# A change to a kernel

A Trainium2 kernel in raw Bass. Each change is traced through the code before it is run; then its result is given, and at the end why.

## The inputs

From the reference program:

~~~python
kernel_name = 'mk_adaln_d1_jaxref_r4_e1a56e'
~~~

The reference program's inputs, by name, type and shape:

~~~text
L0_attn_x: float32 [4, 2048, 256]
L0_attn_w_qkv: float32 [256, 768]
L0_attn_w_proj: float32 [256, 256]
L0_attn_b_proj: float32 [256]
L0_ffn_gate_w: float32 [8, 256]
L0_ffn_w_gate: float32 [8, 256, 352]
L0_ffn_w_up: float32 [8, 256, 352]
L0_ffn_w_down: float32 [8, 352, 256]
L0_ffn_sw_gate: float32 [256, 704]
L0_ffn_sw_up: float32 [256, 704]
L0_ffn_sw_down: float32 [704, 256]
L0_c: float32 [4, 256]
L0_wmod: float32 [256, 1536]
~~~

## The kernel

This version passes the check below. Parts that the changes do not touch are left out, as marked.

~~~python
from contextlib import ExitStack
import numpy as np
import concourse.bass as bass
from concourse import mybir
F32 = mybir.dt.float32
BF16 = mybir.dt.bfloat16
U32 = mybir.dt.uint32
ALU = mybir.AluOpType
ACT = mybir.ActivationFunctionType
AX = mybir.AxisListType
ds = bass.ds
P = 128
B, S, D = 4, 2048, 256
DC = D // P
H, HD = 16, 16
HALF = HD // 2
ST = 512
TPS = ST // P
SPB = S // ST
NT = S // P
HG = 4
GROUPS = B * H // HG
GPB = H // HG
# ... lines 24 to 27 left out
E, F, FS = 8, 352, 704
EPS = 1e-5
# ... lines 30 to 37 left out
TOPK = 2
NST = B * SPB
REGION = B * S + ST
# ... lines 41 to 49 left out
def block_kernel(nc, x, w_qkv, w_proj, b_proj, gate_w, w_gate, w_up, w_down, sw_gate, sw_up, sw_down,
# ... lines 51 to 65 left out
    o_dram = nc.dram_tensor("attn_out", (GROUPS * S, HG * HD), F32, kind="Internal").ap()
    x1_dram = nc.dram_tensor("x_mid", (B * S, D), F32, kind="Internal").ap()
    h2_dram = nc.dram_tensor("h2_t", (B * SPB * P, DC * ST), F32, kind="Internal").ap()
    rows_dram = nc.dram_tensor("expert_rows", (E * REGION, D), F32, kind="Internal").ap()
    made_dram = nc.dram_tensor("expert_made", (NB * ST, D), F32, kind="Internal").ap()
    with ExitStack() as whole:
        def keep(name, shape, dt):
            return whole.enter_context(nc.sbuf_tensor(name, shape, dt))
        C = dict(
            ident=keep("ident", [P, P], F32), ident_b=keep("ident_b", [P, P], BF16),
# ... lines 76 to 91 left out
def stand_alone(eng, held):
    eng.sem_inc(held, 1)
def setup_stage(nc, C, ident_dram, cond, wmod, gate_w):
    with ExitStack() as ctx:
        def sb(name, shape, dt=F32):
            return ctx.enter_context(nc.sbuf_tensor(name, shape, dt))
        def sem(name):
            return ctx.enter_context(nc.semaphore(name))
# ... lines 100 to 121 left out
        ident, ident_b, mod_t = C["ident"], C["ident_b"], C["mod_t"]
# ... lines 123 to 125 left out
        def _(sp):
            sp.dma_start(c_row[:, :], cond).then_inc(loaded, 16)
            sp.dma_start(ident[:, :], ident_dram).then_inc(loaded, 16)
# ... lines 129 to 131 left out
        def _(act):
            act.wait_ge(loaded, 16 * loads)
            act.activation(c_exp[:, :], c_row[:, :], ACT.Exp, scale=-1.0).then_inc(exp_done, 1)
        @block.vector
        def _(v):
            v.wait_ge(exp_done, 1)
            v.tensor_scalar(c_den[:, :], c_exp[:, :], 1.0, None, ALU.add).then_inc(dve, 1)
# ... lines 139 to 147 left out
            v.tensor_copy(c_rep[:, :, :], c_t[:, :, :].rearrange("p c b -> p (c b)").unsqueeze(2)
                          .to_broadcast([P, DC * B, P])).then_inc(c_t_done, 1)
# ... lines 150 to 168 left out
            v.tensor_copy(C["sb"][:, :, :], ps_g[:, :, 0, :])
# ... lines 170 to 194 left out
def qkv_stage(nc, C, x_flat, w_qkv, cos_dram, sin_dram, qk_dram, v_dram):
    QK = 2 * D
    QC = QK // P
    NST = B * SPB
    with ExitStack() as ctx:
        def sb(name, shape, dt=F32):
            return ctx.enter_context(nc.sbuf_tensor(name, shape, dt))
        def ps(name, shape, dt=F32):
            return ctx.enter_context(nc.psum_tensor(name, shape, dt))
        def sem(name):
            return ctx.enter_context(nc.semaphore(name))
        ident, mod_t = C["ident"], C["mod_t"]
# ... lines 207 to 209 left out
        x_in = sb("x_in", [P, 2, TPS, D])
        stats = sb("stats", [P, TPS, 6])
        mv = sb("mv", [P, TPS, 2])
        var = sb("var", [P, TPS])
        rstd = sb("rstd", [P, TPS])
        power = sb("power", [P, TPS])
# ... lines 216 to 227 left out
        held = sem("p1_held")
# ... lines 229 to 232 left out
        stat_done = sem("p1_stat")
        dve_own = sem("p1_dve_own")
        pool_own = sem("p1_pool_own")
        rstd_done = sem("p1_rstd")
# ... lines 237 to 243 left out
        turned = sem("p1_turned")
# ... lines 245 to 253 left out
        def _(sp):
            def load(u, slot, turn):
                sp.wait_ge(x_read, u + 1)
                sp.dma_start(x_in[:, slot, :, :], x_flat[ds(u * ST, ST), :].rearrange("(t p) d -> p t d", p=P)) \
                    .then_inc(x_loaded[slot], 16)
            def body(b, last_batch):
                for s in range(SPB):
# ... lines 261 to 265 left out
                    for hg in range(GPB):
                        row = b * (GPB * S) + (hg * S + s * ST)
# ... lines 268 to 289 left out
            for slot in range(2):
                sp.wait_ge(qk_stored[slot], 16 * QK_DMAS * (NST // 2 + 1))
                sp.wait_ge(v_stored[slot], 16 * V_DMAS * (NST // 2 + 1))
        @block.gpsimd
        def _(pool):
            pool.memset(v_out[:, :, :, :, :].rearrange("p a t h w -> p (a t h w)"), 0.0).then_inc(pool_own, 1)
            pool.wait_ge(pool_own, 1)
            pool.memset(v_out[:, :, :, :, HD:HD + 1].rearrange("p a t h w -> p (a t h) w"), 1.0).then_inc(const_init, 1)
            pool.memset(power[:, :], -0.5).then_inc(pool_own, 1)
            pool.wait_ge(pool_own, 2)
            pool.sem_inc(sum_done, 2)
            pool.sem_inc(part3, 2)
            def rstds(u):
                pool.wait_ge(stat_done, u + 1)
                stand_alone(pool, held)
                pool.tensor_scalar(var[:, :], mv[:, :, 1], EPS, None, ALU.add).then_inc(pool_own, 1)
                pool.wait_ge(pool_own, u + 3)
                pool.tensor_tensor(rstd[:, :], var[:, :], power[:, :], ALU.pow).then_inc(rstd_done, 1)
            def add(u, t):
                n = u * TPS + t
                pool.wait_ge(rope_done, n + 1 + 2)
                pool.wait_ge(turned, n + 1)
                pool.tensor_tensor(qk[:, t % 2, :], rot_c[:, t % 2, :], rot_s[:, t % 2, :], ALU.add).then_inc(sum_done, 1)
            def third(u, t, slot):
                pool.wait_ge(part2, u * TPS + (t + 1))
                pool.tensor_tensor(parts[:, slot, 2, :, t * P:(t + 1) * P], rest[:, t % 2, :, :],
                                   parts[:, slot, 1, :, t * P:(t + 1) * P], ALU.subtract).then_inc(part3, 1)
            def body(b, last_batch):
                for s in range(SPB):
                    u = b * SPB + s
                    add(u, 0)
                    if not (last_batch and s == SPB - 1):
                        rstds(u + 1)
                    add(u, 1)
                    third(u, 0, s % 2)
                    add(u, 2)
                    third(u, 1, s % 2)
                    add(u, 3)
                    third(u, 2, s % 2)
                    third(u, 3, s % 2)
# ... lines 330 to 334 left out
        def _(v):
# ... lines 336 to 338 left out
            def stat(u, slot, turn):
                v.wait_ge(x_loaded[slot], turn * 16)
# ... lines 341 to 347 left out
                last.then_inc(stat_done, 1)
            def normalise(u, slot):
                v.wait_ge(rstd_done, u + 1)
                for t in range(TPS):
                    ins = v.tensor_scalar(xn[:, slot, t, :], x_in[:, slot, t, :], mv[:, t, 0:1], rstd[:, t:t + 1],
                                          ALU.subtract, ALU.mult)
                    ins.then_inc(xn_done, 1)
                v.wait_ge(xn_done, (u + 1) * TPS)
                v.sem_inc(x_read, 1)
# ... lines 357 to 370 left out
            def leave(u, t, slot):
# ... lines 372 to 374 left out
                v.tensor_tensor(rest[:, t % 2, :, :], ps_x[:, t % 2, :, :],
                                parts[:, slot, 0, :, t * P:(t + 1) * P], ALU.subtract).then_inc(rest_done, 1)
            def body(b, last_batch):
                for s in range(SPB):
                    u = b * SPB + s
                    more = not (last_batch and s == SPB - 1)
                    turn = b * 2 + ((s + 1) // 2 + 1)
# ... lines 382 to 400 left out
        def _(act):
# ... lines 402 to 410 left out
            def take_v(u, t, slot, turn):
                if t == 0:
                    act.wait_ge(v_stored[slot], turn * (16 * V_DMAS))
                act.wait_ge(qk_done, u * TPS + (t + 1))
                act.activation(v_out[:, slot, t, :, 0:HD],
                               ps_v[:, t % 2, 0:D].rearrange("p (h d) -> p h d", d=HD), ACT.Copy).then_inc(v_done, 1)
            def first(u, t, slot, turn):
                if t == 0:
                    act.wait_ge(qk_stored[slot], turn * (16 * QK_DMAS))
                act.wait_ge(turned, u * TPS + (t + 1 + 2))
# ... lines 421 to 426 left out
            def body(b, last_batch):
                for s in range(SPB):
                    u, slot = b * SPB + s, s % 2
                    turn = b * 2 + (s // 2 + 1)
# ... lines 431 to 450 left out
        def _(pe):
            pe.sem_inc(turned, 2)
# ... lines 453 to 473 left out
            def turn_qk(u, t):
# ... lines 475 to 479 left out
                last.then_inc(turned, 1)
            def body(b, last_batch):
                for s in range(SPB):
                    u = b * SPB + s
                    products(u, 0, s % 2)
                    products(u, 1, s % 2)
                    turn_qk(u, 0)
                    products(u, 2, s % 2)
                    turn_qk(u, 1)
                    products(u, 3, s % 2)
                    if not (last_batch and s == SPB - 1):
                        turn_h(u + 1, (s + 1) % 2)
                    turn_qk(u, 2)
                    turn_qk(u, 3)
# ... lines 494 to 498 left out
def attention_stage(nc, C, qk_dram, v_dram, o_dram):
    MROWS = 2
    NQ = SPB
# ... lines 502 to 520 left out
    with ExitStack() as ctx:
        def sb(name, shape, dt=F32):
            return ctx.enter_context(nc.sbuf_tensor(name, shape, dt))
        def ps(name, shape, dt=F32):
            return ctx.enter_context(nc.psum_tensor(name, shape, dt))
        def sem(name):
            return ctx.enter_context(nc.semaphore(name))
        ident, ident_b = C["ident"], C["ident_b"]
# ... lines 529 to 539 left out
        o_t = sb("o_t", [P, 2, ST])
# ... lines 541 to 544 left out
        ps_o = ps("ps_o", [P, ST])
        ps_t = ps("ps_t", [P, TPS, P])
        held = sem("p2_held")
        init = sem("p2_init")
        pool_own = sem("p2_pool_own")
# ... lines 550 to 556 left out
        max_own = sem("p2_max_own")
# ... lines 558 to 567 left out
        def _(sp):
# ... lines 569 to 587 left out
            def store_o(g, k):
                sp.wait_ge(o_done, g * NQ + (k + 1 + 1))
                row = g * S + (NQ - 1 - k) * ST
# ... lines 591 to 593 left out
            def body(it, par, loads, maxima):
                g = it * 2 + par
                store_max(g, par, 1)
                for k in range(NQ):
                    if k == 2 and maxima:
                        store_max(g + 1, 1 - par, 0)
                    if loads:
                        sp.wait_ge(scored, g * STEPS + 2 * (LAST_OF[k] + 1))
                        load_region(g + 2, par, NQ - 1 - k)
                    store_o(g, k)
                if loads:
                    sp.wait_ge(pv_done, g * NPOS + (NPOS + PSLOTS))
                    load_v(g + 2, par)
# ... lines 607 to 621 left out
        def _(pool):
            pool.memset(mask_qk[:, :], 0.0).then_inc(pool_own, 1)
            pool.memset(mask_kq[:, :], 0.0).then_inc(pool_own, 1)
            pool.memset(piece_rest[:, :, :].rearrange("p n k -> p (n k)"), LOWEST).then_inc(init, 1)
            pool.wait_ge(pool_own, 2)
# ... lines 627 to 633 left out
        def _(act):
            act.sem_inc(exp_done, 2)
            act.sem_inc(o_copied, 1)
            def copy_o(g, k):
                act.wait_ge(pv_done, g * NPOS + (LAST_OF[k] + 1 + PSLOTS))
                act.wait_ge(o_turned, g * NQ + (k + 1))
                act.activation(o_t[:, k % 2, :], ps_o[:, :], ACT.Copy).then_inc(o_copied, 1)
            with act.Fori(0, GROUPS) as g:
                for u, (qt, kc) in enumerate(POSITIONS):
                    j = max(0, kc - TPS * qt)
                    for pair in range(2):
# ... lines 645 to 647 left out
                        act.activation(probs[:, u % PSLOTS, 2 * pair:2 * pair + 2, j * P:ST],
                                       ps_s[:, pair, :, j * P:ST], ACT.Exp, scale=SCALE).then_inc(exp_done, 1)
# ... lines 650 to 653 left out
        def _(v):
# ... lines 655 to 657 left out
            def piece(gm, what, count):
# ... lines 659 to 663 left out
                v.tensor_reduce(dst, ps_m[:, count_slot[0], 0:w], AX.X, ALU.max).then_inc(m_taken, 1)
            count_slot = [0]
            def negate(gm, l, count):
                v.wait_ge(m_taken, count + 2)
                v.tensor_reduce(nmax[l][:, :], (piece_late, piece_rest)[l][:, :, :], AX.X, ALU.max, negate=True) \
                    .then_inc(max_own, 1)
            def cut(gm, l, count, slot):
# ... lines 671 to 674 left out
                v.tensor_tensor(low[0:n, l, :], ps_m[0:n, slot, 0:P], top[0:n, l, :], ALU.subtract).then_inc(max_cut, 1)
# ... lines 676 to 701 left out
            def body(it, par, maxima):
                g = it * 2 + par
                base = g * NITEM + (NITEM - 1)
                stored = ((max_in[par][0], (it + 1) * (16 * MAX_DMAS)),
                          (max_in[1 - par][1], (it + 1) * (16 * MAX_DMAS)))
                for u in range(NPOS):
                    for i in items_at(u):
                        if maxima or i == 0:
                            item(g + 1, i, base, stored)
                    if u - 3 in LAST_OF:
                        divide(g, LAST_OF.index(u - 3))
                if maxima:
                    negate(g + 1, 1, base + NITEM)
                divide(g, NQ - 1)
# ... lines 716 to 724 left out
        def _(pe):
# ... lines 726 to 728 left out
            def item(gm, i, base, slot, turn):
# ... lines 730 to 732 left out
                if isinstance(what, str):
                    l = 1 if what == "turn rest" else 0
                    pe.wait_ge(max_own, (gm - l) * 2 + (l + 1))
                    stand_alone(pe, held)
                    pe.transpose(ps_m[0:COUNT[l][0], bank, 0:P], nmax[l][:, :], ident[:, :]).then_inc(m_done, 1)
                    return
                kt, qi, h = what
                if i == 1 or ITEMS[i - 1][0] != kt:
                    pe.wait_ge(qk_in[slot][kt], turn * (16 * LOADS))
# ... lines 742 to 763 left out
            def values(g, u, slot, pair):
# ... lines 765 to 769 left out
                for h in (2 * pair, 2 * pair + 1):
                    last = pe.matmul(ps_o[h * VW:(h + 1) * VW, j * P:ST], vs[:, slot, kc, h * VW:(h + 1) * VW],
# ... lines 772 to 775 left out
            def turn_o(g, k):
                pe.wait_ge(o_copied, g * NQ + (k + 1 + 1))
                pe.wait_ge(o_done, g * NQ + (k + 1))
                for t in range(TPS):
                    last = pe.transpose(ps_t[:, t, :], o_t[:, k % 2, t * P:(t + 1) * P], ident[:, :])
                last.then_inc(o_turned, 1)
            def body(it, par, maxima):
# ... lines 783 to 785 left out
                for u, (qt, kc) in enumerate(POSITIONS):
# ... lines 787 to 792 left out
                    for step in range(4):
                        if step < 2:
                            scores(g, u, par, step)
                        elif u > 0:
                            values(g, u - 1, par, step - 2)
                        for i in todo[len(todo) * step // 4:len(todo) * (step + 1) // 4]:
# ... lines 799 to 804 left out
            for i in range(1, NITEM):
                item(0, i, -1, 0, 1)
            with pe.Fori(0, GROUPS // 2 - 1) as it:
                body(it, 0, True)
                body(it, 1, True)
            body(GROUPS // 2 - 1, 0, True)
# ... lines 811 to 816 stand in the diff
        def ps(name, shape, dt=F32):
            return ctx.enter_context(nc.psum_tensor(name, shape, dt))
        def sem(name):
            return ctx.enter_context(nc.semaphore(name))
        ident, ga, gate_t, sb_row, cb_row = (C[k] for k in ("ident", "ga", "gate_t", "sb", "cb"))
        count = C["count"]
        wp = sb("wp", [P, DC, D])
        bp = sb("bp", [P, D])
        bga = sb("bga", [P, B, D])
        iota = sb("iota", [P, TPS, E])
        o_in = sb("o_in", [P, 2, TPS, D])
        x_in = sb("x_in3", [P, 2, TPS, D])
        o_t = sb("o_t3", [P, 2, DC, ST])
        y = sb("y", [P, 2, TPS, D])
        xb = sb("xb", [P, 2, TPS, D])
        x1 = sb("x1", [P, 2, TPS, D])
        stats = sb("stats3", [P, TPS, 6])
        mv = sb("mv3", [P, TPS, 2])
        var = sb("var3", [P, TPS])
        power = sb("power3", [P, TPS])
# ... lines 837 to 843 stand in the diff
        ex = sb("ex", [P, TPS, E])
        z = sb("z", [P, TPS])
        rz = sb("rz", [P, TPS])
        sc = sb("sc", [P, TPS, E])
        best = sb("best", [P, TPS, 8])
        which = sb("which", [P, TPS, 8], U32)
# ... lines 850 to 853 left out
        hit = sb("hit", [P, TOPK, TPS, E])
        chosen = sb("chosen", [P, TPS, E], BF16)
        strict = sb("strict", [P, P], BF16)
        ones = sb("ones", [P, P], BF16)
        place = sb("place", [P, TPS, E])
        placed = sb("placed", [P, TOPK, TPS, E])
        rank = sb("rank", [P, TOPK, TPS])
        totals = sb("totals", [P, E])
        at_f = sb("at_f", [P, TOPK, TPS])
        at = sb("at", [P, 2, TOPK * TPS], U32)
        ps_o = ps("ps_o3", [P, DC, ST])
        ps_p = ps("ps_p", [P, TPS, D])
        ps_h = ps("ps_h", [P, DC, ST])
        ps_l = ps("ps_l", [P, 1, TPS, E])
        ps_rank = ps("ps_rank", [P, TPS + 1, E])
        ps_r, ps_all = ps_rank[:, 0:TPS, :], ps_rank[:, TPS, :]
        held = sem("p3_held")
        consts = sem("p3_consts")
        in_done = [sem(f"p3_in{i}") for i in range(2)]
        o_read = sem("p3_o_read")
        xb_done = sem("p3_xb")
        ot_done = sem("p3_ot")
        ot_read = sem("p3_ot_read")
        y_done = sem("p3_y")
        x1_done = sem("p3_x1")
        x1_read = sem("p3_x1_read")
        dve_own = sem("p3_dve_own")
        stat_done = sem("p3_stat")
        pool_own = sem("p3_pool_own")
        rstd_done = sem("p3_rstd")
        turned = sem("p3_turned")
        h2_done = sem("p3_h2")
# ... lines 886 to 891 stand in the diff
        rows_done = sem("p3_rows")
        chosen_done = sem("p3_chosen")
        ranked = sem("p3_ranked")
        late_own = sem("p3_late_own")
        at_done = sem("p3_at")
        scattered = sem("p3_scattered")
        rows_out = sem("p3_rows_out")
# ... lines 899 to 905 stand in the diff
        def _(sp):
# ... lines 907 to 942 stand in the diff
        @block.gpsimd
        def _(pool):
            pool.memset(power[:, :], -0.5).then_inc(pool_own, 1)
            pool.wait_ge(pool_own, 1)
            pool.wait_ge(consts, 48)
            for b in range(B):
                last = pool.tensor_tensor(bga[:, b, :], ga[:, b, :], bp[:, :], ALU.mult)
# ... lines 950 to 1026 stand in the diff
            v.sem_inc(x1_read, 2)
            v.sem_inc(at_done, 1)
# ... lines 1029 to 1039 stand in the diff
                last.then_inc(dve_own, 1)
                v.wait_ge(dve_own, u + 1)
                stand_alone(v, held)
# ... lines 1043 to 1048 stand in the diff
                                           ALU.subtract, ALU.mult)
                last.then_inc(x1_read, 1)
                v.wait_ge(x1_read, u + 1 + 2)
                v.tensor_tensor(scaled[:, :, :], xn[:, :, :], cb_row[:, ds(b, 1), :].to_broadcast([P, TPS, D]),
# ... lines 1053 to 1059 stand in the diff
                def step(ins):
                    n[0] += 1
                    ins.then_inc(late_own, 1)
                    v.wait_ge(late_own, u * LATE + n[0])
                v.wait_ge(ranked, u + 1)
                v.tensor_copy(totals[:, :], ps_all[:, :])
                step(v.tensor_tensor(place[:, :, :], ps_r, count[:, :].unsqueeze(1).to_broadcast([P, TPS, E]), ALU.add))
                for i in range(TOPK):
                    last = v.tensor_tensor(placed[:, i, :, :], hit[:, i, :, :], place[:, :, :], ALU.mult)
                step(last)
                v.tensor_tensor(count[:, :], totals[:, :], count[:, :], ALU.add)
                step(v.tensor_reduce(rank[:, :, :], placed[:, :, :, :], AX.X, ALU.add))
                v.tensor_copy(C["rank"][:, ds(u * TOPK, TOPK), :], rank[:, :, :])
                v.tensor_copy(C["which"][:, ds(u * TOPK, TOPK), :],
                              which_f[:, :, 0:TOPK].rearrange("p t i -> p i t"))
                step(v.scalar_tensor_tensor(at_f[:, :, :], which_f[:, :, 0:TOPK].rearrange("p t i -> p i t"),
                                            float(REGION), rank[:, :, :], ALU.mult, ALU.add))
# ... lines 1077 to 1091 stand in the diff
                step(v.tensor_tensor(sc[:, :, :], ex[:, :, :], wide(rz[:, :]), ALU.mult))
                stand_alone(v, held)
                for t in range(TPS):
                    last = v.max(best[:, t, :], sc[:, t, :])
                step(last)
                stand_alone(v, held)
                for t in range(TPS):
                    last = v.max_index(which[:, t, :], best[:, t, :], sc[:, t, :])
                step(last)
                step(v.tensor_copy(which_f[:, :, :], which[:, :, :]))
                step(v.tensor_tensor(s2[:, :], best[:, :, 0], best[:, :, 1], ALU.add))
                step(v.tensor_scalar(s2[:, :], s2[:, :], 1e-20, None, ALU.add))
                step(v.reciprocal(r2[:, :], s2[:, :]))
                v.scalar_tensor_tensor(w2[:, :, :], best[:, :, 0:2], ROUTE_SCALE, wide(r2[:, :], 2), ALU.mult, ALU.mult)
                for i in range(TOPK):
                    last = v.tensor_tensor(hit[:, i, :, :], iota[:, :, :], wide(which_f[:, :, i]), ALU.is_equal)
                step(last)
# ... lines 1109 to 1130 stand in the diff
            pe.sem_inc(ot_read, 1)
            def front(u, slot, turn):
                pe.wait_ge(in_done[slot], turn * (16 * IN_DMAS))
                pe.wait_ge(ot_done, u * DC + DC)
                for c in range(DC):
                    for t in range(TPS):
                        last = pe.transpose(ps_o[:, c, t * P:(t + 1) * P], o_in[:, slot, t, c * P:(c + 1) * P], ident[:, :])
                last.then_inc(o_read, 1)
                pe.wait_ge(ot_done, u * DC + (DC + 2))
                pe.wait_ge(y_done, u + 1)
                for t in range(TPS):
                    for c in range(DC):
# ... lines 1143 to 1154 stand in the diff
                    for c in range(DC):
                        last = pe.matmul(ps_l[:, 0, t, :], h2[:, slot, c, t * P:(t + 1) * P], gate_t[:, c, :],
                                         start=(c == 0), stop=(c == DC - 1))
                last.then_inc(logits, 1)
            def ranks(u):
                pe.wait_ge(chosen_done, u + 1)
                pe.wait_ge(at_done, u + 1)
                for t in range(TPS + 1):
                    terms = [(ones, before) for before in range(t)] + ([(strict, t)] if t < TPS else [])
                    for i, (lhs, tile) in enumerate(terms):
# ... lines 1165 to 1186 stand in the diff
    full = F // P
    WDMAS = 2 * DC + 2
    with ExitStack() as ctx:
        def sb(name, shape, dt=F32):
            return ctx.enter_context(nc.sbuf_tensor(name, shape, dt))
        def ps(name, shape, dt=F32):
            return ctx.enter_context(nc.psum_tensor(name, shape, dt))
        def sem(name):
            return ctx.enter_context(nc.semaphore(name))
        ident, count = C["ident"], C["count"]
# ... lines 1197 to 1207 left out
        plan = sb("plan", [P, 2, NB], U32)
        pad_f = sb("pad_f", [P, E])
        pad_at = sb("pad_at", [P, E], U32)
        mine = sb("mine", [P, NST * TOPK * TPS, E])
        made_f = sb("made_f", [P, NST * TOPK * TPS])
# ... lines 1213 to 1230 left out
        x_in = [sem(f"p4_x_in{i}") for i in range(2)]
# ... lines 1232 to 1242 left out
        def _(sp):
# ... lines 1244 to 1248 left out
            for e in range(E):
                row = sp.value_load(pad_at[0:1, e:e + 1], min_val=0, max_val=E * REGION - ST)
                sp.dma_start(rows_dram[ds(row, ST), :].rearrange("(t p) d -> p t d", p=P), zeros[:, :, :]) \
# ... lines 1252 to 1254 left out
            def load(j, slot, reused):
                row = sp.value_load(plan[0:1, 0, ds(j, 1)], min_val=0, max_val=E * REGION - ST)
                e = sp.value_load(plan[0:1, 1, ds(j, 1)], min_val=0, max_val=E - 1)
# ... lines 1258 to 1269 left out
                sp.dma_start(x_r[:, slot, :, :], rows_dram[ds(row, ST), :].rearrange("(t p) d -> p t d", p=P)) \
                    .then_inc(x_in[slot], 16)
            def body(it, slots, last):
                for slot in slots:
                    j = it * 2 + slot
                    if not last:
                        load(j + 1, 1 - slot, True)
                    sp.wait_ge(made_done, j + 2)
                    sp.dma_start(made_dram[ds(j * ST, ST), :].rearrange("(t p) d -> p t d", p=P), made[:, slot, :, :]) \
                        .then_inc(made_stored[slot], 16)
# ... lines 1280 to 1290 left out
        def _(act):
            act.sem_inc(silu_done, 2)
            act.sem_inc(xt_done, DC)
            def copy_x(j, slot):
                for c in range(DC):
                    act.wait_ge(x_turned, j * DC + (c + 1 + DC))
                    act.activation(x_t[:, slot, c, :], ps_x[:, c, :], ACT.Copy).then_inc(xt_done, 1)
            def body(it, slots, last):
                for slot in slots:
                    j = it * 2 + slot
                    for i, (f, m) in enumerate(CHUNKS):
                        half = (slot + i) % 2
                        act.wait_ge(gu_done, j * NC + (i + 1))
                        act.wait_ge(hid_done, j * NC + (i + 1))
                        act.activation(act_g[0:m, half, :], ps_g[0:m, half, :], ACT.Silu).then_inc(silu_done, 1)
                        if i == 1 and not last:
                            copy_x(j + 1, 1 - slot)
# ... lines 1308 to 1312 left out
        def _(v):
# ... lines 1314 to 1316 left out
            def step(ins):
                n[0] += 1
                ins.then_inc(step_done, 1)
                v.wait_ge(step_done, n[0])
# ... lines 1321 to 1353 left out
            def body(it, slots):
                for slot in slots:
                    j = it * 2 + slot
                    for i, (f, m) in enumerate(CHUNKS):
                        half = (slot + i) % 2
                        v.wait_ge(silu_done, j * NC + (i + 1 + 2))
                        v.wait_ge(down_done, j * NC + (i + 1))
                        v.tensor_tensor(hid[0:m, i, :], act_g[0:m, half, :], ps_u[0:m, half, :], ALU.mult) \
                            .then_inc(hid_done, 1)
                    v.wait_ge(down_done, j * NC + 2 * NC)
                    v.wait_ge(made_stored[slot], it * 16 + 16)
                    v.tensor_copy(made[:, slot, :, :], ps_d[:, :, :]).then_inc(made_done, 1)
# ... lines 1366 to 1369 left out
        def _(pe):
            pe.sem_inc(x_turned, DC)
            pe.sem_inc(down_done, NC)
            def turn(j, slot, turn_no):
                pe.wait_ge(x_in[slot], turn_no * 16)
# ... lines 1375 to 1401 left out
            def body(it, slots, last):
                for slot in slots:
                    j = it * 2 + slot
                    for i in range(NC):
                        up(j, i, slot, it + 1)
                        if i > 0:
                            down(j, i - 1, slot)
                        if i == 1 and not last:
                            turn(j + 1, 1 - slot, it + (1 + slot))
                    down(j, NC - 1, slot)
# ... lines 1412 to 1415 left out
def shared_stage(nc, C, h2_dram, x1_dram, made_dram, sw_gate, sw_up, sw_down, out_flat):
# ... lines 1417 to 1421 left out
    with ExitStack() as ctx:
        def sb(name, shape, dt=F32):
            return ctx.enter_context(nc.sbuf_tensor(name, shape, dt))
        def ps(name, shape, dt=F32):
            return ctx.enter_context(nc.psum_tensor(name, shape, dt))
        def sem(name):
            return ctx.enter_context(nc.semaphore(name))
# ... lines 1429 to 1432 left out
        h2 = sb("h2_5", [P, 2, DC, ST])
        x1 = sb("x1_5", [P, 2, TPS, D])
# ... lines 1435 to 1448 left out
        held = sem("p5_held")
        w_in = sem("p5_weights")
        in_done = [sem(f"p5_in{i}") for i in range(2)]
# ... lines 1452 to 1469 left out
        def _(sp):
# ... lines 1471 to 1474 left out
            def load(u, slot):
                sp.wait_ge(h2_read, u + 1)
                sp.wait_ge(out_done, u + 1)
                sp.dma_start(h2[:, slot, :, :].rearrange("p c t -> p (c t)"), h2_dram[ds(u * P, P), :]) \
                    .then_inc(in_done[slot], 16)
                sp.dma_start(x1[:, slot, :, :], x1_dram[ds(u * ST, ST), :].rearrange("(t p) d -> p t d", p=P)) \
                    .then_inc(in_done[slot], 16)
            def body(it, last):
                for slot in range(2):
                    u = it * 2 + slot
                    if not (last and slot):
                        load(u + 1, 1 - slot)
                    sp.wait_ge(out_done, u + 1 + 2)
                    sp.dma_start(out_flat[ds(u * ST, ST), :].rearrange("(t p) d -> p t d", p=P), y_out[:, :, :]) \
                        .then_inc(stored, 16)
# ... lines 1490 to 1494 left out
            sp.wait_ge(stored, 16 * (NST + 1))
        @block.gpsimd
        def _(pool):
            pool.sem_inc(out_done, 2)
            def gather(u, slot):
                pool.wait_ge(got_used, u + 1)
                stand_alone(pool, held)
                pool.tensor_copy(at_now[:, slot, :].rearrange("p (i t) -> p i t", i=TOPK),
                                 made_at[:, ds(u * TOPK, TOPK), :]).then_inc(at_copied, 1)
# ... lines 1504 to 1509 left out
            def body(it, last):
                for slot in range(2):
                    u = it * 2 + slot
                    if not (last and slot):
                        gather(u + 1, 1 - slot)
                    pool.wait_ge(in_done[slot], it * 32 + 32)
                    pool.wait_ge(gated_done, u + 1 + 1)
                    pool.wait_ge(stored, u * 16 + 16)
                    pool.tensor_tensor(y_out[:, :, :], gated[:, :, :], x1[:, slot, :, :], ALU.add).then_inc(out_done, 1)
# ... lines 1519 to 1533 left out
        def _(v):
# ... lines 1535 to 1550 left out
            with v.Fori(0, NST // 2) as it:
# ... lines 1552 to 1554 left out
                v.tensor_copy(gb_now[:, :], gb[:, ds(it, 1), :].rearrange("p o d -> p (o d)")).then_inc(now, 1)
                v.wait_ge(now, it + 1)
                for slot in range(2):
# ... lines 1558 to 1568 left out
                    v.tensor_tensor(total[:, :, :], ps_d[:, slot, :, :], mix[:, :, :], ALU.add).then_inc(summed, 1)
# ... lines 1570 to 1574 left out
        def _(pe):
# ... lines 1576 to 1599 left out
            with pe.Fori(0, NST // 2) as it:
                for slot in range(2):
                    u = it * 2 + slot
                    pe.wait_ge(in_done[slot], it * 32 + 32)
# ... lines 1604 to 1625 left out
~~~

## The check

Each version is built for the chip and then run in the instruction-level simulator with its race detector on. The run must end, and the outputs must be finite and agree with the reference within bounds. A version can fail by a data race, a semaphore race, a deadlock, NaN or inf, wrong values, a read of memory that it has not written, or a refusal by the build. The simulator fills memory that was never written with NaN and refuses most reads of bytes that still belong to an earlier tile. The race detector takes semaphore waits and drains, with what follows from them, as order. Queue order serves between TensorE's matmuls and transposes, except in the row-tile case below; on another engine it does not order a compute instruction's write after an earlier compute instruction's read, whatever the distance. It also counts as data races, when nothing orders them, two engines on one PSUM bank and 32-partition quadrant, reads included; two matmuls from different row tiles of one tiling mode into one bank and quadrant; and two Pool instructions in which different Q7 cores both read or both write the same 16 partitions, the cores being counted from each operand's start partition. A wait on an engine's compute instruction covers its earlier compute instructions. Most reads of SBUF or PSUM bytes last written under another tensor's name are refused, padding included.

## Change 1, to the kernel above

~~~diff
--- before.py
+++ after.py
@@ -811,6 +811,18 @@
             body(GROUPS // 2 - 1, 1, False)
 def middle_stage(nc, C, o_dram, x_flat, w_proj, b_proj, iota_dram, x1_dram, h2_dram,
                  rows_dram):
+    FIRST, LAST = -3, NST
+    RSLOTS = 4
+    def steps_of(run, engine):
+        def within(u):
+            return lambda k: 0 <= u + k < NST
+        for u in range(FIRST, SPB):
+            run(u // SPB, u % SPB, within(u))
+        with engine.Fori(1, B - 1) as b:
+            for s in range(SPB):
+                run(b, s, lambda k: True)
+        for u in range((B - 1) * SPB, LAST + 1):
+            run(u // SPB, u % SPB, within(u))
     with ExitStack() as ctx:
         def sb(name, shape, dt=F32):
             return ctx.enter_context(nc.sbuf_tensor(name, shape, dt))
@@ -837,7 +849,7 @@
         rstd = sb("rstd3", [P, TPS])
         xn = sb("xn3", [P, TPS, D])
         scaled = sb("scaled", [P, TPS, D])
-        rows = sb("rows", [P, 2, TPS, D])
+        rows = sb("rows", [P, RSLOTS, TPS, D])
         h2 = sb("h2", [P, 2, DC, ST])
         lg = sb("lg", [P, TPS, E])
         lmax = sb("lmax", [P, TPS])
@@ -886,6 +898,7 @@
         logits = sem("p3_logits")
         lmax_done = sem("p3_lmax")
         ex_done = sem("p3_ex")
+        max_own = sem("p3_max")
         route = sem("p3_route")
         init = sem("p3_init")
         scale_done = sem("p3_scale")
@@ -899,7 +912,7 @@
         x1_stored = [sem(f"p3_x1_stored{i}") for i in range(2)]
         h2_stored = [sem(f"p3_h2_stored{i}") for i in range(2)]
         IN_DMAS = 1 + GPB
-        ROUTE = 12
+        ROUTE = 11
         LATE = 4
         block = ctx.enter_context(nc.Block())
         @block.sync
@@ -907,36 +920,31 @@
             sp.dma_start(wp[:, :, :], w_proj.rearrange("(c p) n -> p c n", p=P)).then_inc(consts, 16)
             sp.dma_start(bp[:, :], b_proj.rearrange("(o d) -> o d", o=1).to_broadcast([P, D])).then_inc(consts, 16)
             sp.dma_start(iota[:, :, :], iota_dram).then_inc(consts, 16)
-            def load(u, slot, row):
+            def load(u, slot, b, part):
                 sp.wait_ge(o_read, u + 1)
                 sp.wait_ge(xb_done, u + 1)
                 for hg in range(GPB):
                     sp.dma_start(o_in[:, slot, :, hg * HG * HD:(hg + 1) * HG * HD],
-                                 o_dram[ds(row + hg * S, ST), :].rearrange("(t p) d -> p t d", p=P)) \
-                        .then_inc(in_done[slot], 16)
+                                 o_dram[ds(b * (GPB * S) + (hg * S + part * ST), ST), :]
+                                 .rearrange("(t p) d -> p t d", p=P)).then_inc(in_done[slot], 16)
                 sp.dma_start(x_in[:, slot, :, :], x_flat[ds(u * ST, ST), :].rearrange("(t p) d -> p t d", p=P)) \
                     .then_inc(in_done[slot], 16)
-            def store(u, slot):
-                sp.wait_ge(x1_done, u + 1)
-                sp.dma_start(x1_dram[ds(u * ST, ST), :].rearrange("(t p) d -> p t d", p=P), x1[:, slot, :, :]) \
-                    .then_inc(x1_stored[slot], 16)
-                sp.wait_ge(h2_done, u * DC + (DC + 2))
-                sp.dma_start(h2_dram[ds(u * P, P), :], h2[:, slot, :, :].rearrange("p c t -> p (c t)")) \
-                    .then_inc(h2_stored[slot], 16)
-            def body(b, last_batch):
-                for s in range(SPB):
-                    u = b * SPB + s
-                    if not (last_batch and s == SPB - 1):
-                        row = b * (GPB * S) + (GPB * S if s == SPB - 1 else (s + 1) * ST)
-                        load(u + 1, (s + 1) % 2, row)
-                    store(u, s % 2)
+            def run(b, s, has):
+                u = b * SPB + s
+                if has(3):
+                    load(u + 3, (s + 1) % 2, b + (s + 3) // SPB, (s + 3) % SPB)
+                if has(2):
+                    sp.wait_ge(x1_done, u + 3)
+                    sp.dma_start(x1_dram[ds((u + 2) * ST, ST), :].rearrange("(t p) d -> p t d", p=P), x1[:, s % 2, :, :]) \
+                        .then_inc(x1_stored[s % 2], 16)
+                if has(1):
+                    sp.wait_ge(h2_done, u * DC + (2 * DC + 2))
+                    sp.dma_start(h2_dram[ds((u + 1) * P, P), :], h2[:, (s + 1) % 2, :, :].rearrange("p c t -> p (c t)")) \
+                        .then_inc(h2_stored[(s + 1) % 2], 16)
             for slot in range(2):
                 sp.sem_inc(x1_stored[slot], 16)
                 sp.sem_inc(h2_stored[slot], 16)
-            load(0, 0, 0)
-            with sp.Fori(0, B - 1) as b:
-                body(b, False)
-            body(B - 1, True)
+            steps_of(run, sp)
             for slot in range(2):
                 sp.wait_ge(x1_stored[slot], 16 * (NST // 2 + 1))
                 sp.wait_ge(h2_stored[slot], 16 * (NST // 2 + 1))
@@ -950,77 +958,67 @@
             last.then_inc(pool_own, 1)
             pool.wait_ge(pool_own, 2)
             pool.sem_inc(xb_done, 2)
-            pool.sem_inc(rows_out, 2)
+            pool.sem_inc(rows_out, RSLOTS)
             pool.memset(count[:, :], 0.0).then_inc(init, 1)
             pool.memset(ones[:, :], 1.0).then_inc(init, 1)
             pool.memset(strict[:, :], 1.0).then_inc(init, 1)
             pool.wait_ge(init, 3)
             pool.affine_select(out=strict[:, :], in_=strict[:, :], compare_op=ALU.is_ge, fill=0.0, base=-1,
                                pattern=[[1, P]], channel_multiplier=-1).then_inc(init, 1)
-            def scatter(u, slot):
+            def scatter(u, slot, rslot):
                 pool.wait_ge(at_done, u + 2)
                 stand_alone(pool, held)
                 for j in range(TOPK * TPS):
                     pool.indirect_dma_start(rows_dram, bass.IndirectOffsetOnAxis(at[:, slot, j:j + 1], 0),
-                                            rows[:, slot, j % TPS, :], None).then_inc(scattered, 16)
+                                            rows[:, rslot, j % TPS, :], None).then_inc(scattered, 16)
                 pool.wait_ge(scattered, u * (16 * TOPK * TPS) + 16 * TOPK * TPS)
                 pool.sem_inc(rows_out, 1)
-            def front(u, slot, turn, b):
-                pool.wait_ge(in_done[slot], turn * (16 * IN_DMAS))
-                stand_alone(pool, held)
-                pool.tensor_tensor(xb[:, slot, :, :], x_in[:, slot, :, :], bga[:, ds(b, 1), :].to_broadcast([P, TPS, D]),
-                                   ALU.add).then_inc(xb_done, 1)
-                pool.wait_ge(xb_done, u + 1 + 2)
-                pool.wait_ge(y_done, u + 1 + 1)
-                pool.wait_ge(x1_stored[slot], turn * 16)
-                pool.wait_ge(x1_read, u + 1)
-                pool.tensor_tensor(x1[:, slot, :, :], y[:, slot, :, :], xb[:, slot, :, :], ALU.add).then_inc(x1_done, 1)
-            def back(u, slot):
-                pool.wait_ge(stat_done, u + 1)
-                stand_alone(pool, held)
-                pool.tensor_scalar(var[:, :], mv[:, :, 1], EPS, None, ALU.add).then_inc(pool_own, 1)
-                pool.wait_ge(pool_own, u + 3)
-                pool.tensor_tensor(rstd[:, :], var[:, :], power[:, :], ALU.pow).then_inc(rstd_done, 1)
-            def body(b, first_batch, last_batch):
-                for s in range(SPB):
-                    u = b * SPB + s
-                    if not (last_batch and s == SPB - 1):
-                        front(u + 1, (s + 1) % 2, b * 2 + ((s + 1) // 2 + 1), b + 1 if s == SPB - 1 else b)
-                    back(u, s % 2)
-                    if not (first_batch and s == 0):
-                        scatter(u - 1, (s + 1) % 2)
-            front(0, 0, 1, 0)
-            body(0, True, False)
-            with pool.Fori(1, B - 1) as b:
-                body(b, False, False)
-            body(B - 1, False, True)
-            scatter(NST - 1, (NST - 1) % 2)
+            def run(b, s, has):
+                u = b * SPB + s
+                slot = s % 2
+                turn = b * 2 + (s // 2 + 2)
+                if has(2):
+                    pool.wait_ge(in_done[slot], turn * (16 * IN_DMAS))
+                    stand_alone(pool, held)
+                    pool.tensor_tensor(xb[:, slot, :, :], x_in[:, slot, :, :],
+                                       bga[:, ds(b + (s + 2) // SPB, 1), :].to_broadcast([P, TPS, D]), ALU.add) \
+                        .then_inc(xb_done, 1)
+                if has(1):
+                    pool.wait_ge(stat_done, u + 2)
+                    stand_alone(pool, held)
+                    pool.tensor_scalar(var[:, :], mv[:, :, 1], EPS, None, ALU.add).then_inc(pool_own, 1)
+                    pool.wait_ge(pool_own, u + 4)
+                    pool.tensor_tensor(rstd[:, :], var[:, :], power[:, :], ALU.pow).then_inc(rstd_done, 1)
+                if has(2):
+                    pool.wait_ge(xb_done, u + 3 + 2)
+                    pool.wait_ge(y_done, u + 3 + 1)
+                    pool.wait_ge(x1_stored[slot], turn * 16)
+                    pool.wait_ge(x1_read, u + 3)
+                    pool.tensor_tensor(x1[:, slot, :, :], y[:, slot, :, :], xb[:, slot, :, :], ALU.add) \
+                        .then_inc(x1_done, 1)
+                if has(-1):
+                    scatter(u - 1, (s - 1) % 2, (s - 1) % RSLOTS)
+            steps_of(run, pool)
         @block.scalar
         def _(act):
             act.sem_inc(ot_done, 2)
             act.sem_inc(h2_done, 2)
-            def front(u, slot):
-                act.wait_ge(ot_read, u + 1)
-                act.wait_ge(o_read, u + 1 + 2)
-                for c in range(DC):
-                    act.activation(o_t[:, slot, c, :], ps_o[:, c, :], ACT.Copy).then_inc(ot_done, 1)
-            def back(u, slot, turn):
-                act.wait_ge(h2_stored[slot], turn * 16)
-                for c in range(DC):
-                    act.wait_ge(turned, u * DC + (c + 1))
-                    act.activation(h2[:, slot, c, :], ps_h[:, c, :], ACT.Copy).then_inc(h2_done, 1)
-                act.wait_ge(lmax_done, u + 1)
-                act.activation(ex[:, :, :], lg[:, :, :], ACT.Exp).then_inc(ex_done, 1)
-            def body(b, last_batch):
-                for s in range(SPB):
-                    u = b * SPB + s
-                    if not (last_batch and s == SPB - 1):
-                        front(u + 1, (s + 1) % 2)
-                    back(u, s % 2, b * 2 + (s // 2 + 1))
-            front(0, 0)
-            with act.Fori(0, B - 1) as b:
-                body(b, False)
-            body(B - 1, True)
+            def run(b, s, has):
+                u = b * SPB + s
+                if has(2):
+                    act.wait_ge(ot_read, u + 3)
+                    act.wait_ge(o_read, u + 3 + 2)
+                    for c in range(DC):
+                        act.activation(o_t[:, s % 2, c, :], ps_o[:, c, :], ACT.Copy).then_inc(ot_done, 1)
+                if has(0):
+                    act.wait_ge(lmax_done, u + 1)
+                    act.activation(ex[:, :, :], lg[:, :, :], ACT.Exp).then_inc(ex_done, 1)
+                if has(1):
+                    act.wait_ge(h2_stored[(s + 1) % 2], b * 32 + (16 * ((s + 1) // 2) + 16))
+                    for c in range(DC):
+                        act.wait_ge(turned, u * DC + (c + 1 + DC))
+                        act.activation(h2[:, (s + 1) % 2, c, :], ps_h[:, c, :], ACT.Copy).then_inc(h2_done, 1)
+            steps_of(run, act)
         @block.vector
         def _(v):
             v.sem_inc(y_done, 1)
@@ -1029,11 +1027,11 @@
             v.wait_ge(init, 4)
             def wide(a, m=E):
                 return a.unsqueeze(2).to_broadcast([P, TPS, m])
-            def front(u, slot, b):
+            def project(u, slot, b):
                 v.wait_ge(ot_read, u + 1 + 1)
                 v.tensor_tensor(y[:, slot, :, :], ps_p[:, :, :], ga[:, ds(b, 1), :].to_broadcast([P, TPS, D]),
                                 ALU.mult).then_inc(y_done, 1)
-            def normalise(u, slot, b):
+            def statistics(u, slot):
                 v.wait_ge(x1_done, u + 1)
                 for t in range(TPS):
                     last = v.bn_stats(stats[:, t, :], x1[:, slot, t, :])
@@ -1043,6 +1041,7 @@
                 for t in range(TPS):
                     last = v.bn_aggr(mv[:, t, :], stats[:, t, :])
                 last.then_inc(stat_done, 1)
+            def normalise(u, slot, rslot, b):
                 v.wait_ge(rstd_done, u + 1)
                 for t in range(TPS):
                     last = v.tensor_scalar(xn[:, t, :], x1[:, slot, t, :], mv[:, t, 0:1], rstd[:, t:t + 1],
@@ -1053,7 +1052,7 @@
                                 ALU.mult).then_inc(scale_done, 1)
                 v.wait_ge(scale_done, u + 1)
                 v.wait_ge(rows_out, u + 1)
-                v.tensor_tensor(rows[:, slot, :, :], scaled[:, :, :], sb_row[:, ds(b, 1), :].to_broadcast([P, TPS, D]),
+                v.tensor_tensor(rows[:, rslot, :, :], scaled[:, :, :], sb_row[:, ds(b, 1), :].to_broadcast([P, TPS, D]),
                                 ALU.add).then_inc(rows_done, 1)
             def locate(u, slot):
                 n = [0]
@@ -1077,15 +1076,17 @@
                 assert n[0] == LATE
                 v.tensor_copy(at[:, slot, :], at_f[:, :, :].rearrange("p i t -> p (i t)")).then_inc(at_done, 1)
                 v.wait_ge(at_done, u + 2)
-            def route_tokens(u, slot):
+            def less_maximum(u):
+                v.wait_ge(logits, u + 1)
+                v.tensor_reduce(lmax[:, :], ps_l[:, 0, :, :], AX.X, ALU.max).then_inc(max_own, 1)
+                v.wait_ge(max_own, u + 1)
+                v.tensor_tensor(lg[:, :, :], ps_l[:, 0, :, :], wide(lmax[:, :]), ALU.subtract).then_inc(lmax_done, 1)
+            def choose(u):
                 n = [0]
                 def step(ins):
                     n[0] += 1
                     ins.then_inc(route, 1)
                     v.wait_ge(route, u * ROUTE + n[0])
-                v.wait_ge(logits, u + 1)
-                step(v.tensor_reduce(lmax[:, :], ps_l[:, 0, :, :], AX.X, ALU.max))
-                v.tensor_tensor(lg[:, :, :], ps_l[:, 0, :, :], wide(lmax[:, :]), ALU.subtract).then_inc(lmax_done, 1)
                 v.wait_ge(ex_done, u + 1)
                 step(v.tensor_reduce(z[:, :], ex[:, :, :], AX.X, ALU.add))
                 step(v.reciprocal(rz[:, :], z[:, :]))
@@ -1109,22 +1110,22 @@
                 step(v.tensor_copy(C["weight"][:, ds(u * TPS, TPS), :], w2[:, :, :]))
                 v.tensor_tensor(chosen[:, :, :], hit[:, 0, :, :], hit[:, 1, :, :], ALU.add).then_inc(chosen_done, 1)
                 assert n[0] == ROUTE
-            def body(b, first_batch, last_batch):
-                for s in range(SPB):
-                    u = b * SPB + s
-                    if not (last_batch and s == SPB - 1):
-                        front(u + 1, (s + 1) % 2, b + 1 if s == SPB - 1 else b)
-                    normalise(u, s % 2, b)
-                    if not (first_batch and s == 0):
-                        locate(u - 1, (s + 1) % 2)
-                    route_tokens(u, s % 2)
+            def run(b, s, has):
+                u = b * SPB + s
+                if has(2):
+                    project(u + 2, s % 2, b + (s + 2) // SPB)
+                if has(1):
+                    statistics(u + 1, (s + 1) % 2)
+                if has(-1):
+                    locate(u - 1, (s - 1) % 2)
+                if has(0):
+                    less_maximum(u)
+                if has(1):
+                    normalise(u + 1, (s + 1) % 2, (s + 1) % RSLOTS, b + (s + 1) // SPB)
+                if has(0):
+                    choose(u)
             v.wait_ge(consts, 48)
-            front(0, 0, 0)
-            body(0, True, False)
-            with v.Fori(1, B - 1) as b:
-                body(b, False, False)
-            body(B - 1, False, True)
-            locate(NST - 1, (NST - 1) % 2)
+            steps_of(run, v)
         @block.tensor
         def _(pe):
             pe.sem_inc(o_read, 2)
@@ -1143,12 +1144,12 @@
                         last = pe.matmul(ps_p[:, t, :], o_t[:, slot, c, t * P:(t + 1) * P], wp[:, c, :],
                                          start=(c == 0), stop=(c == DC - 1))
                 last.then_inc(ot_read, 1)
-            def back(u, slot):
+            def back(u, slot, rslot):
                 pe.wait_ge(rows_done, u + 1)
                 pe.wait_ge(h2_done, u * DC + DC)
                 for c in range(DC):
                     for t in range(TPS):
-                        last = pe.transpose(ps_h[:, c, t * P:(t + 1) * P], rows[:, slot, t, c * P:(c + 1) * P], ident[:, :])
+                        last = pe.transpose(ps_h[:, c, t * P:(t + 1) * P], rows[:, rslot, t, c * P:(c + 1) * P], ident[:, :])
                     last.then_inc(turned, 1)
                 pe.wait_ge(h2_done, u * DC + (DC + 2))
                 for t in range(TPS):
@@ -1165,22 +1166,17 @@
                         last = pe.matmul(ps_rank[:, t, :], lhs[:, :], chosen[:, tile, :], start=(i == 0),
                                          stop=(i == len(terms) - 1))
                 last.then_inc(ranked, 1)
-            def body(b, first_batch, last_batch):
-                for s in range(SPB):
-                    u = b * SPB + s
-                    if not (last_batch and s == SPB - 1):
-                        front(u + 1, (s + 1) % 2, b * 2 + ((s + 1) // 2 + 1))
-                    if not (first_batch and s == 0):
-                        ranks(u - 1)
-                    back(u, s % 2)
+            def run(b, s, has):
+                u = b * SPB + s
+                if has(2):
+                    front(u + 2, s % 2, b * 2 + (s // 2 + 2))
+                if has(-1):
+                    ranks(u - 1)
+                if has(1):
+                    back(u + 1, (s + 1) % 2, (s + 1) % RSLOTS)
             pe.wait_ge(consts, 48)
             pe.wait_ge(init, 4)
-            front(0, 0, 1)
-            body(0, True, False)
-            with pe.Fori(1, B - 1) as b:
-                body(b, False, False)
-            body(B - 1, False, True)
-            ranks(NST - 1)
+            steps_of(run, pe)
 def expert_stage(nc, C, rows_dram, made_dram, steps_dram, plan_dram, w_gate, w_up, w_down):
     CHUNKS = [(f, min(P, F - f)) for f in range(0, F, P)]
     NC = len(CHUNKS)
~~~

### Trace

1. Hunks, in order.
 - `steps_of`: steps u = -3..3, a Fori over b = 1..B-2, then u = 12..16 (SPB = 4, B = 4, NST = 16).
 - `rows` goes from 2 to RSLOTS = 4 slots, 4 KiB each per partition (+8 KiB).
 - New semaphore `max_own`; ROUTE goes from 12 to 11.
 - SP: load(u+3), x1 store (u+2), h2 store (u+1).
 - Pool: `rows_out` seed 4; xb(u+2), rstd(u+1), x1(u+2), scatter(u-1).
 - Scalar: o_t copy (u+2), exp(u), h2 copy (u+1).
 - Vector: project(u+2), statistics(u+1), locate(u-1), less_maximum(u), normalise(u+1), choose(u).
 - PE: front(u+2), ranks(u-1), back(u+1).

2. Loop bounds and indices. `with engine.Fori(1, B - 1) as b` covers u = 4..11. The tail starts at (B-1)*SPB = 12 and runs to 16. The head uses u//SPB = -1 and u%SPB = 1,2,3 for u = -3,-2,-1, so u = b*SPB+s holds. has(3) is true for u = -3..12, has(2) for -2..13, has(1) for -1..14, has(0) for 0..15, has(-1) for 1..16. Each tile is handled once. In the Fori, u+3 reaches 14 and u-1 is at least 3, so `lambda k: True` is right.

3. Slots. load(u+3) uses (s+1)%2, equal to (u+3)%2. Batch is b+(s+3)//SPB and part is (s+3)%SPB: u = -3 gives b = -1, s = 1, batch 0, part 0. At u = 12, tile 15 gives batch 3, part 3. scatter(u-1): (s-1)%4 with s = 0 gives 3, the slot of tile 4b-1. At u = 16, b = 4, s = 0, rslot 3 and tile 15. normalise (s+1)%4 matches tile u+1.

4. Turns. Tile m = u+2 needs turn m//2+1. With turn = b*2+(s//2+2): u = -2 (b=-1, s=2) gives -2+3 = 1; u = -1 (s=3) gives 1; u = 0 gives 2; u = 13 (b=3, s=1) gives 8 for tile 15. `in_done` waits turn*16*IN_DMAS, correct. `x1_stored` is seeded 16, so turn*16 means the tile m-2 store is done. h2: b*32+16*((s+1)//2)+16 for tile u+1: u = -1 gives -32+32+16 = 16; u = 0 gives 16; u = 1 gives 32 for tile 2; u = 14 (s=2) gives 96+16+16 = 128 for tile 15, correct.

5. Shared `in_done[slot]`: can tile m+2's DMAs fill tile m's count? load(m+2) waits o_read ≥ m+3 and xb_done ≥ m+3. With o_read seeded 2, this is PE's transposes of m, and xb of m likewise. Both waited the complete count for m. Closed by those two waits.

6. o_t and ps_p. PE front(m): `ot_done` ≥ 2m+2 (seeded 2) means copies of m-1 left ps_o. Then transposes and o_read = m+3. Scalar waits ot_read ≥ m+1; seeded 1, this is front(m-1)'s matmuls. Then copy, and ot_done reaches 2m+4, PE's next wait. y_done ≥ m+1 (seeded 1): project(m-1) read ps_p. Project(m) waits ot_read ≥ m+2. It writes y slot m%2, last read by Pool's x1(m-2); is that ordered? Vector's statistics(m-2) waited x1_done ≥ m-1 in step u = m-3, earlier than project(m) at u = m-2. Closed.

7. x1 and xb. xb(m) writes slot m%2, read by x1(m-2) on Pool: queue order is not enough for write after read on Pool. Is there a wait covering x1(m-2)? Pool at step u = m-3 waits stat_done ≥ u+2 = m-1, which is statistics(m-2), itself after x1_done m-1. That precedes xb(m). x1(m) overwrites slot read by normalise(m-2): `x1_read` ≥ u+3 = m+1, seeded 2, so m-1 increments: tile m-2's xn. Good; statistics(m-2) precede it. x1_stored covers the DMA.

8. stats, mv, var, rstd. stats for m are overwritten while bn_aggr(m-1) read them: Vector's normalise(m-1) waited rstd_done ≥ m, which follows stat_done. bn_aggr writes mv, read by Pool `var` (m-1, completed through rstd_done) and by xn(m-1), completed through `x1_read` ≥ m+2 in normalise(m-1). var(m) against pow(m-1): Pool at the intervening scatter does not wait for pow, but stat_done ≥ m+1 follows Vector's normalise(m-1), which waited rstd_done. rstd(m) overwrites values xn(m-1) read; stat_done m+1 covers Vector's earlier instructions. pool_own starts at 2, var(m) makes it m+3, wait u+4 = m+3. Correct.

9. xn/scaled. `scaled`(m) overwrites what rows add (m-1) read; `xn`(m) overwrites scaled(m-1)'s source, covered by scale_done. For the rows add (m-1): between them choose(m-2) runs many `step` waits, and a wait covers earlier instructions. For m = 1, choose is absent at u = -1; at u = 0 project, statistics(1) waits dve_own ≥ 2 on bn_stats, issued after the rows add(0). Closed.

10. rows. rows_out seed 4, wait m+1 means scatter(m-4) done when m ≥ 4: m+1-4 = m-3 scatters, tiles 0..m-4. PE transposes of m-4: is normalise(m) after back(m-4)? Vector waited logits for u = m-1 in less_maximum. Closed. Scatter reads rows(m) after at_done m+2, issued by Vector after rows add(m).

11. Could Pool and Vector cycle? At step u Vector: project(u+2) needs PE front(u+2), which needs xs loaded, and y_done u+3. statistics(u+1) needs x1(u+1), Pool's previous step u-1. Pool x1(u+2) at step u needs x1_read ≥ u+3, xn(u), Vector step u-1. Pool rstd(u+1) needs Vector statistics in step u, earlier than normalise. locate(u-1) needs ranked u, PE step u after front(u+2). ranks needs chosen_done u, Vector step u-1. normalise(u+1) waits rows_out u+2: scatters through u-3, Pool step u-2. less_maximum(u) needs logits(u), PE back(u) at step u-1, which needs rows(u) at Vector step u-1 and h2 copy(u), Scalar step u-1 after exp(u-1). exp(u-1) needs lmax_done u, before normalise(u) in Vector step u-1. h2 copy waits store(u-2), SP step u-3. SP load(u+3) waits o_read u+4, front(u+1) at PE step u-1, and xb(u+1) at Pool u-1. SP x1 store(u+2) waits Pool step u, which needs PE front(u+2), loaded at SP step u-1. The order closes without a cycle.

12. PSUM and logits. back(u+1) writes ps_l at PE step u. Could it overwrite ps_l while Vector's less_maximum(u) reads? It waits rows_done ≥ u+2, normalise(u+1), issued after less_maximum(u); its increment covers earlier Vector instructions. So the reads are finished. ps_h: h2_done ≥ 2(u+1)+2 means copies of u are done. ranks(u-1) writes ps_rank; Vector read of ranks(u-2) done through `at_done` ≥ u. Each tensor has its bank: ps_o 2, ps_p 2, ps_h 2, ps_l 1, ps_rank 1, total 8.

13. PE/Scalar bank overlap within ps_h. Transposes of c write bank c; Scalar copies c after turned 2m+c+1. h2 writes m wait the store of m-2; PE logits(m-2) reads precede transposes(m) whose `turned` was awaited. Closed.

14. lmax/lg/ex. `lmax_done` after the tensor_tensor reading ps_l. lg(u) overwrites what exp(u-1) read: choose(u-1) waited ex_done ≥ u. ex(u) overwrites ex read by choose(u-1): lmax_done u+1 follows those. lmax(u) overwrites what lg(u-1) read; choose(u-1)'s ex_done wait follows lmax_done. `max_own` counts one per tile, wait u+1.

15. ROUTE count of printed `step` calls in choose: z, rz, sc, best, which, which_f, s2 add, s2 tensor_scalar, reciprocal, hit, weight copy: 11, and `assert n[0] == ROUTE` holds. LATE is unchanged.

16. hit, which_f and chosen. Locate(u-1) reads hit(u-1) and which_f(u-1) before choose(u) rewrites them; locate ends with `v.wait_ge(at_done, u + 2)`. chosen(u) overwrites ranks(u-1)'s operand: locate waited ranked. `at` slot (u-1)%2 overwrites indices of scatter(u-3). In step u, locate(u-1) comes before normalise(u+1), whose wait is rows_out ≥ u+2. The last wait before locate is normalise(u) in step u-1: rows_out ≥ u+1, so u-3 scatters, tiles 0..u-4. Is scatter(u-3) itself ordered?

17. Other routes for scatter(u-3), which Pool runs at step u-2. Its end is `pool.wait_ge(scattered, ...)`, so later Pool work carries it. Pool step u-1 issues rstd(u) and x1(u+1). Vector's normalise(u) waited rstd_done ≥ u+1, and statistics(u+1), before locate, waits x1_done ≥ u+2. Both follow scatter(u-3). For the tail, u = 15: statistics(16) is absent, yet normalise(15) in step 14 waited rstd(15), Pool step 14, after scatter(12) at step 13. For u = 16: locate(15) needs scatter(13), Pool step 14's end. Vector's last Pool waits are rstd_done ≥ 16 and rows_out ≥ 16, at step 14. rstd(15) at Pool step 14 precedes scatter(13) in that step. rows_out ≥ 16 gives scatters 0..11. Step 15 on Vector has locate(14), less_maximum(15), choose(15): no Pool wait.

18. Does anything else carry scatter(13) to locate(15)? Locate(15) waits `ranked` ≥ 16; PE ranks(15) waits chosen_done and at_done, both from Vector. PE's back(15) and front(15) need nothing from Pool steps 14 or later; SP's and Scalar's tail waits likewise. Both tile 13 and 15 use slot (s-1)%2 = 1. So `v.tensor_copy(at[:, slot, :], ...)` of tile 15 writes indices that the Pool's indirect DMAs of tile 13 read, with nothing ordering them. In the old order rows_out, with two slots, bounded this: normalise(15) waited 16 with seed 2, giving scatters 0..13. Four slots removed that wait.

19. Forecast: step counts, slots and the wait graph fit elsewhere, and the riskiest remainder is `at`, two slots deep while `rows_out` now allows four. At tile 15 the Vector write to `at[:, 1, :]` is unordered after scatter(13)'s reads. A detector working from semaphore order should report it even if timing keeps the accesses apart. The likely failure is a data race at the very end of the stage.

Verdict before the run: it fails with a data race (chance of passing: 12 in 100).

### Result

The version failed with a data race.

~~~text
RaceCondition: Single-core race (core 0)
WRITE(at) without proper synchronization with prior op READ(at) that updates p3_scattered to 1680, but this WRITE only waited on p3_scattered >= 1664.
Prior Instruction I-11581 :  PL DMACopy out=[dt.float32@expert_rows_set:[[256, 69632], [1, 256]]] in=[dt.float32@rows_set+1024:[[4096, 128], [1, 256]], dt.uint32@at_set+8:[[16, 128], [1, 1]], R[Pool_last_index_11579]] queue=qPoolDynamic mode=Copy oob_is_err=True cce_op=AluOpType.bypass single_packet=False ant_dge_precooked=False  update:S[p3_scattered]+=16
Current Instruction I-13032 : DVE TensorCopy wait:S[p3_late_own]>=64 out=[dt.uint32@at_set+8:[[16, 128], [1, 8]]] in=[dt.float32@at_f_set:[[8, 128], [1, 8]]]  update:S[p3_at]++1
~~~

## Trying a fix

Step 18 found this fault. The message's I-13032 is locate(15) writing `at` slot 1; 1664 = 13 * 128 counts scatters 0 to 12, and 1680 is the first indirect DMA of scatter(13), I-11581. The write must wait for scatter(u - 2).

~~~diff
--- before.py
+++ after.py
@@ -1075,4 +1075,5 @@
                                             float(REGION), rank[:, :, :], ALU.mult, ALU.add))
                 assert n[0] == LATE
+                v.wait_ge(rows_out, u + (RSLOTS - 1))
                 v.tensor_copy(at[:, slot, :], at_f[:, :, :].rearrange("p i t -> p (i t)")).then_inc(at_done, 1)
                 v.wait_ge(at_done, u + 2)
~~~

With seed 4, `rows_out` at u + 3 means u - 1 finished scatters, so scatter(u - 2) has read its slot; locate(0) and locate(1) pass on the seed. Vector waits at step u + 1 for Pool step u - 1, which needs only Vector work through step u - 1, so no cycle arises. Pool's increments stay in order. Space is unchanged. A second, hidden race in a later stage is the main remaining risk. Chance of passing: 90 in 100.

The patched version passed the check.

The pass confirms that the added wait closes the reported race and hangs nothing in the simulator; the patched version was not run on a chip. The patch cures the fault with just the order the two-slot `at` needs. In steps 1 to 14 it asks, ahead of `less_maximum(u)`, for the count `normalise(u + 1)` waits for later. It adds no order there or in step 15: `normalise(u)`, one Vector step earlier, already waited for rstd(u), which Pool issues after scatter(u - 3) has ended. Only locate(15), in step 16, gains an order.

## Why change 1 failed

In the version before the change, the seed of 2 made `normalise(15)`'s wait on `rows_out` prove scatters 0 to 13. There, rstd(15) also came a step after scatter(13).

The message asks for synchronization between the read and the overwrite; by the check's terms, semaphore waits and drains, with what follows from them, give it. The Trainium skill's big-picture page calls unsynchronised access to the same memory a real hazard, so a chip could scatter tile 13 through tile 15's indices (not run).

The trace in hindsight. The trace's forecast was right. Steps 16 to 18 decided it: step 17 places rstd(15) ahead of scatter(13), and step 18 names the tiles, the slot and the two accesses.

One supporting remark is false. Step 18 says "PE's back(15) and front(15) need nothing from Pool steps 14 or later". In fact back(15) waits `rows_done` >= 16, so it follows `normalise(15)` and rstd(15), Pool step 14. Scalar's wait on `turned` for tile 15 and SP's wait on that tile's `h2_done` follow back(15), so "SP's and Scalar's tail waits likewise" is false too. rstd(15) still precedes scatter(13), so the finding stands.

The patched version's pass supports the closed doubts about turns, slots and deadlock in the simulator.

To carry over. When a pipeline change gives one buffer more slots and raises its free-slot seed, or moves a signal earlier in its queue, check every other buffer that the wait on it protected. Recount the last tiles separately, where later tiles' waits drop out.
